# A change to a kernel

A Trainium2 kernel in raw Bass for eight cores. Each change is traced through the code before it is run; then its result is given, and at the end why.

## The inputs

The reference program's inputs, by name, type and shape, before any split over the cores:

~~~text
L0_attn_tokens: float32 [16, 2048, 1024]
L0_attn_norm_w: float32 [1024]
L0_attn_W_in: float32 [256, 1024]
L0_attn_b_in: float32 [256]
L0_attn_W_out: float32 [1024, 256]
L0_attn_b_out: float32 [1024]
L0_attn_W_skip: float32 [1024, 1024]
L0_attn_b_skip: float32 [1024]
L0_attn_log_decay: float32 [256]
L0_ffn_w1: float32 [4096, 1024]
L0_ffn_conv_w: float32 [4096, 1, 3]
L0_ffn_conv_b: float32 [4096]
L0_ffn_w2: float32 [1024, 4096]
L1_attn_wq: float32 [1024, 1024]
L1_attn_wk: float32 [1024, 1024]
L1_attn_wv: float32 [1024, 1024]
L1_attn_wo: float32 [1024, 1024]
L1_ffn_U1: float32 [1024, 256]
L1_ffn_V1: float32 [256, 4096]
L1_ffn_b1: float32 [4096]
L1_ffn_U2: float32 [4096, 256]
L1_ffn_V2: float32 [256, 1024]
L1_ffn_b2: float32 [1024]
~~~

## The kernel

This version passes the check below. Parts that the changes do not touch are left out, as marked.

~~~python
import contextlib
import numpy as np
import concourse.bass as bass
import concourse.mybir as mybir
from concourse.bass_utils import run_bass_kernel_spmd
F32 = mybir.dt.float32
BF16 = mybir.dt.bfloat16
F16 = mybir.dt.float16
FP8 = mybir.dt.float8e4
I16 = mybir.dt.int16
AF = mybir.ActivationFunctionType
ALU = mybir.AluOpType
AX = mybir.AxisListType
NCORE = 8
B, S, D = 16, 2048, 1024
BPC = B // NCORE
TOK = BPC * S
NT = TOK // 128
NW = TOK // 512
MAGIC = 1536.0
BIG = 1.0e30
XR = 12
XT = 14
class Own:
    def __init__(self, sem):
        self.sem, self.n = sem, 0
    def step(self):
        self.n += 1
        return self.sem, 1
    def last(self):
        return self.sem, self.n
class Signals:
    def __init__(self, nc, stk):
        def sem(name):
            return stk.enter_context(nc.semaphore(name))
        def sems(name, n):
            return [sem("%s%d" % (name, i)) for i in range(n)]
        self.own_v, self.own_g = sem("own_v"), sem("own_g")
# ... lines 39 to 45 stand in the diff
        self.w_load = sems("w_load", 8)
        self.v_out, self.c_out = sems("v_out", 2), sems("c_out", 2)
        self.v_in = sems("v_in", 6)
        self.w_read, self.w_done = sem("w_read"), sem("w_done")
        self.w_acc, self.w_tot, self.w_mean = sem("w_acc"), sem("w_tot"), sem("w_mean")
        self.x_aggr, self.x_small, self.x_norm = sem("x_aggr"), sem("x_small"), sem("x_norm")
        self.x_turn, self.x_take = sem("x_turn"), sem("x_take")
        self.y_mm, self.y_pre, self.y_ln = sem("y_mm"), sem("y_pre"), sem("y_ln")
        self.y_small, self.y_scaled, self.y_done = sem("y_small"), sem("y_scaled"), sem("y_done")
        self.a_up, self.a_u, self.a_scan = sem("a_up"), sem("a_u"), sem("a_scan")
        self.a_sb, self.a_skip = sem("a_sb"), sem("a_skip")
        self.q_mean, self.q_cen, self.q_max = sem("q_mean"), sem("q_cen"), sem("q_max")
        self.q_scale, self.q_z, self.q_int = sem("q_scale"), sem("q_z"), sem("q_int")
        self.q_turn, self.q_take = sem("q_turn"), sem("q_take")
        self.c_up, self.c_mid, self.c_tap = sem("c_up"), sem("c_mid"), sem("c_tap")
        self.c_silu, self.c_edge, self.c_ext = sem("c_silu"), sem("c_edge"), sem("c_ext")
        self.c_fold, self.c_maxT, self.c_qmax = sem("c_fold"), sem("c_maxT"), sem("c_qmax")
        self.c_rep, self.c_s2, self.c_qs = sem("c_rep"), sem("c_s2"), sem("c_qs")
        self.c_u, self.c_r, self.c_int = sem("c_u"), sem("c_r"), sem("c_int")
        self.c_down, self.c_pst, self.c_pv = sem("c_down"), sem("c_pst"), sem("c_pv")
        self.c_tl, self.c_res = sem("c_tl"), sem("c_res")
        self.e_v, self.e_g, self.e_s, self.e_p = sem("e_v"), sem("e_g"), sem("e_s"), sem("e_p")
# ... lines 68 to 75 left out
        self.o_pm, self.o_tl, self.o_x3 = sem("o_pm"), sem("o_tl"), sem("o_x3")
        self.f_p, self.f_pT, self.f_h = sem("f_p"), sem("f_pT"), sem("f_h")
        self.f_hs, self.f_q, self.f_qv, self.f_qs = sem("f_hs"), sem("f_q"), sem("f_qv"), sem("f_qs")
class Dram:
    def __init__(self, nc):
# ... lines 81 to 102 left out
        self.v1 = ext("f_v1d", [256, 4096])
        self.u2 = ext("f_u2d", [4096, 256])
        self.v2 = ext("f_v2d", [256, 1024])
# ... lines 106 to 109 left out
class Memory:
# ... lines 111 to 121 left out
    def common(self, stk):
        def sb(name, shape, dt):
            return stk.enter_context(self.nc.sbuf_tensor(name, shape, dt))
        self.ident = sb("ident", [128, 128], BF16)
        self.identf = sb("identf", [128, 128], F32)
        self.idh = sb("idh", [128, 128], F16)
# ... lines 128 to 167 left out
        def sb(name, shape, dt):
            return stk.enter_context(self.nc.sbuf_tensor(name, shape, dt))
# ... lines 170 to 204 left out
    def ffn(self, stk):
        def sb(name, shape, dt):
            return stk.enter_context(self.nc.sbuf_tensor(name, shape, dt))
# ... lines 208 to 210 left out
        self.czt = sb("c_zt", [128, 1024], F16)
# ... lines 212 to 219 left out
        ur = sb("c_ur", [128, 2, 4, 128], F16)
# ... lines 221 to 227 left out
        self.ve = sb("c_ve", [48, 9], F32)
# ... lines 229 to 235 left out
        self.xe = self.cxr[1][0:48]
        self.ze = self.uf[0][0:48].rearrange("p c t -> p (c t)").bitcast(F16)
# ... lines 238 to 246 left out
    def attention(self, stk):
        def sb(name, shape, dt):
            return stk.enter_context(self.nc.sbuf_tensor(name, shape, dt))
# ... lines 250 to 262 left out
        self.bzt = [sb("b_zt%d" % i, [128, 1024], F16) for i in range(2)]
        self.vg += [sb("b_vg%d" % i, [128, 16, 65], BF16) for i in range(3, 6)]
        self.pr.append(sb("b_pr1", [128, 4, 128], BF16))
# ... lines 266 to 270 left out
        self.pr += [sb("b_pr%d" % i, [128, 4, 128], BF16) for i in range(2, 6)]
        self.cx = [sb("b_cx%d" % i, [128, 16, 64], F32) for i in range(2)]
        self.prT = [sb("b_prT%d" % i, [128, 8, 128], BF16) for i in range(2)]
        self.psPP = ps("b_psPP", [128, 1024], F32)
        self.psP = [self.psPP[:, 512 * i:512 * (i + 1)] for i in range(2)]
        bank = ps("b_psX", [128, 512], F32)
        self.psP.append(ps("b_psP2", [128, 512], F32)[:])
        self.hpsT = self.psP[2].bitcast(BF16).rearrange("p (c t) -> p c t", c=8)
        self.psS = [ps("b_psS%d" % i, [128, 4, 128], F32) for i in range(2)]
        self.bpsT = ps("b_psT", [128, 8, 128], BF16)
        psA = ps("b_psA", [128, 512], F32)
        self.bpsX = bank[:].bitcast(F16).rearrange("p (c t) -> p c t", c=8)
        self.psA = [b[:, 0:260].rearrange("p (j d) -> p j d", j=4) for b in (psA, bank)]
    def tail(self, stk):
        def sb(name, shape, dt):
            return stk.enter_context(self.nc.sbuf_tensor(name, shape, dt))
        def ps(name, shape, dt):
            return stk.enter_context(self.nc.psum_tensor(name, shape, dt))
        self.u1 = sb("f_u1", [128, 8, 256], BF16)
        self.v1 = sb("f_v1", [128, 2, 4096], BF16)
        self.u2 = self.spare[:, 0:16384].bitcast(BF16).rearrange("p (c n) -> p c n", n=256)
# ... lines 292 to 314 stand in the diff
        self.fpsT = ps("f_psT", [128, 8, 128], BF16)
def x_loaded(n):
    return 32 * (n // XR) + 16
def x_stored(n):
    return 32 * (n // XR) + 32
def fx_base(slot):
    return 32 * len(range(slot, NT, XR)) if slot < XR else 0
def fx_loaded(n):
    return fx_base(n % XT) + 32 * (n // XT) + 16
def fx_stored(n):
    return fx_base(n % XT) + 32 * (n // XT) + 32
def r_loaded(n):
    return 32 * (n // 2) + 16
def r_stored(n):
    return 32 * (n // 2) + 32
def c_loaded(n):
    base = (128, 128, 128, 128, 512, 512, 64, 64)[n % 8]
    return base + 16 * (n // 8) + 16
class Pieces:
    def __init__(self, steps, slots, lag, loads, reads, rounds):
        self.steps, self.slots, self.lag = steps, slots, lag
# ... lines 336 to 364 left out
def load_piece(E, m, s, p, ring, src, j, first=()):
# ... lines 366 to 368 left out
        for sem, value in first:
            E.wait_ge(sem, value)
    elif p.steps[old][0] == "sum":
# ... lines 372 to 374 left out
    E.dma_start(out=ring[j % p.slots], in_=src[w][n]).then_inc(s.w_load[j % p.slots], 16)
# ... lines 376 to 383 left out
        E.activation(integers(st), st, AF.Identity, scale=rs[:, w:w + 1])._wait_ge(
            s.w_mean, mean[w]).then_inc(s.w_read, 1)
# ... lines 386 to 393 left out
def mean_sums(E, s, p, acc, n, no, w):
    E.reduce_sum(acc[:, 32:33], acc[:, 0:n], axis=AX.X)._wait_ge(
# ... lines 396 to 408 left out
def scan_sync(E, m, s, d):
# ... lines 410 to 412 left out
    def fetch(n):
        if n >= XR:
            E.wait_ge(s.xio[n % XR], x_stored(n - XR))
        E.dma_start(out=m.axs[n % XR][:], in_=x_t[n]).then_inc(s.xio[n % XR], 16)
    for n in range(4):
        fetch(n)
    E.dma_start(out=m.st_in[:], in_=d.w_in_t.rearrange("(c p) n -> p c n", p=128)).then_inc(
        s.ld_win, 16)
    for j in range(2):
        E.dma_start(out=m.st_sk[:, 4 * j:4 * j + 4, :], in_=wsk_r[:, 4 * j:4 * j + 4, :]).then_inc(
            s.ld_wsk[j], 16)
    E.dma_start(out=m.st_out[:], in_=d.w_out_t.rearrange("(c p) e -> p c e", p=128)).then_inc(
        s.ld_wout, 16)
    for n in range(4, 12):
        fetch(n)
    E.dma_start(out=m.cw[:], in_=d.conv_w[:]).then_inc(s.ld_conv, 16)
    E.dma_start(out=m.cb[:], in_=d.conv_b[:]).then_inc(s.ld_conv, 16)
    for n in range(NT + 4):
        if n >= 4 and n + 8 < NT:
            fetch(n + 8)
# ... lines 433 to 453 left out
        E.dma_start(out=dst, in_=src).then_inc(s.ld_const, 16)
# ... lines 455 to 478 left out
        E.dma_start(out=y_t[n], in_=m.axs[n % XR][:]).then_inc(s.xio[n % XR], 16)
# ... lines 480 to 710 left out
def measure_vector(E, m, s, own, i, k):
# ... lines 712 to 723 left out
    if i in (3, 5, 7, 9):
        t = (i - 3) // 2
        n = 4 * k + t
        E.reduce_max(sm[:, 0, t:t + 1], m.cxs[n % 4][:], axis=AX.X,
                     apply_absolute_value=True)._wait_ge(s.q_cen, n + 1).then_inc(s.q_max, 1)
def measure_gpsimd(E, m, s, own, i, k):
# ... lines 730 to 732 left out
        n = 4 * k + t
        x = m.cxs[n % 4]
        E.tensor_scalar(x[:], x[:], -1.0, mv[:, t, 0:1], ALU.mult, ALU.add)._wait_ge(
            s.q_mean, n + 1).then_inc(s.q_cen, 1)
    if i == 11:
        am, ve, rs, a, a7, rc, iv, _ = (sm[:, j, :] for j in range(8))
        if k >= 2:
            E.wait_ge(s.q_int, 4 * (k - 2) + 4)
        E.tensor_scalar(ve, mv[:, :, 1], 1e-5, None, ALU.add)._wait_ge(
            s.q_max, 4 * k + 4).then_inc(*own.step())
        E.tensor_tensor(rs, ve, m.expo[:, 0, :], ALU.pow)._wait_ge(*own.last()).then_inc(*own.step())
        E.tensor_tensor(a, am, rs, ALU.mult)._wait_ge(*own.last()).then_inc(*own.step())
        E.tensor_scalar(a7, a, 1e-5, 1.0 / 127.0, ALU.max, ALU.mult)._wait_ge(
            *own.last()).then_inc(*own.step())
        E.tensor_tensor(rc, a7, m.expo[:, 1, :], ALU.pow)._wait_ge(*own.last()).then_inc(*own.step())
        E.tensor_tensor(iv, rc, rs, ALU.mult)._wait_ge(*own.last()).then_inc(*own.step())
        E.tensor_scalar(iv, iv, -1.0, None, ALU.mult)._wait_ge(*own.last()).then_inc(s.q_scale, 1)
SLOTS = [(k, i) for k in range(NW + 2) for i in range(32)]
ROUNDING = {}
for _n in range(32):
    ROUNDING.setdefault(4 + _n // 2 if _n < 8 else _n, []).append(_n)
# ... lines 754 to 763 stand in the diff
    return (k, i - 1) if i else (k - 1, 31)
def ended(k, i, d):
    g = 32 * k + i - d - 47
    return g // 8 if g >= 0 and g % 8 == 0 and g // 8 < NT else None
def down_piece(k, i):
    g = 32 * (k - 1) + i - 8
    return g if 0 <= g < 32 * NW else None
def w2_places(k, i):
    if k or i == 13 or i > 29:
        return []
    first = 2 * i - (0 if i < 13 else 2)
    return [first, first + 1]
def sum_places(k, i):
    if k != NW - 1 or i < 4:
        return []
    first = (i - 4) + len([j for j in range(4, i) if j % 6 == 0])
    return [first, first + 1] if i % 6 == 0 else [first]
def round_place(k, i):
    c = 32 * (k - NW) + i - 3
    return c if 0 <= c <= 32 else None
def quant_times(i, first):
# ... lines 785 to 788 left out
    hi = t0 + 512 if w % 4 == 3 else t0 + 513
    return t0, lo, hi, 6 * w + (1 if w % 4 == 0 else 0)
def t_sources(d):
    return [[d.wq[nm][128 * c:128 * (c + 1), :] for c in range(8)] for nm in "qkvo"]
def ffn_sync(E, m, s, d):
    x_t, y_t = tiles(d.x1), tiles(d.x2)
    w_src, t_src = w_sources(d), t_sources(d)
    def fetch(n):
        E.wait_ge(s.q_z, n - 3)
        E.dma_start(out=m.cxs[n % 4][:], in_=x_t[n]).then_inc(s.tile_io[n % 4], 16)
    def fetch_residual(n):
        if n >= 2:
            E.wait_ge(s.tile_io[4 + n % 2], r_stored(n - 2))
        elif n:
            E.wait_ge(s.e_p, 1)
        E.dma_start(out=m.cxr[n % 2][:], in_=x_t[n]).then_inc(s.tile_io[4 + n % 2], 16)
    for n in range(24, NT):
        E.wait_ge(s.xio[n % XR], x_stored(n))
        if n >= 26:
            load_piece(E, m, s, W_FFN, m.w2_ring, w_src, n - 26)
# ... lines 809 to 814 stand in the diff
        E.dma_start(out=m.xe[r0:6 * w + 3, :], in_=d.x1[lo:t0 + 2, :]).then_inc(s.ld_edge, 16)
# ... lines 816 to 823 stand in the diff
                if c < 2:
                    E.wait_ge(s.y_mm, NT)
                load_piece(E, m, s, W_FFN, m.w2_ring, w_src, c + 6)
        t = ended(k, i, 3)
        if t is not None:
            E.wait_ge(s.c_res, t + 1)
            E.dma_start(out=y_t[t], in_=m.cxr[t % 2][:]).then_inc(s.tile_io[4 + t % 2], 16)
            if t + 2 < NT:
                fetch_residual(t + 2)
        if (k, i) == (NW - 1, 0):
            for j in range(6):
                first = [(s.q_z, NT - 3 + j)] if j < 4 else [(s.c_up, 32 * (NW - 1))]
                load_piece(E, m, s, W_SUM, m.t_ring, t_src, j, first)
        for c in sum_places(k, i):
            if c and c + 5 < 32:
                load_piece(E, m, s, W_SUM, m.t_ring, t_src, c + 5)
        if (k, i) == (NW, 0):
            for j in range(8):
                first = ([(s.w_read, W_SUM.read((30, 31, 26, 27, 28, 29)[j]))] if j < 6
                         else [(s.c_up, 32 * NW)])
                load_piece(E, m, s, W_RND, m.t_ring, t_src, j, first)
# ... lines 845 to 847 left out
        if k + 1 < NW and quant_times(i, 13) is not None:
            n = 4 * (k + 1) + quant_times(i, 13)
            if n + 4 < NT:
                fetch(n + 4)
# ... lines 852 to 858 left out
            fetch_residual(1)
def attn_fetch(E, m, s, d, k):
    x_t = d.x2.rearrange("(k s p) d -> k p s d", p=128, s=4)
    if k >= 2:
        E.wait_ge(s.q_z, NT + 4 * (k - 2) + 4)
    E.dma_start(out=m.bxs[k % 2], in_=x_t[k]).then_inc(s.tile_io[6 + k % 2], 16)
def ffn_scalar(E, m, s):
    def quantise(n):
        E.wait_ge(s.q_scale, n // 4 + 1)
        if n:
            E.wait_ge(s.q_int, n)
        E.activation(m.czt[:], m.cxs[n % 4][:], AF.Identity, bias=m.cmagic[:],
                     scale=m.csm[n // 4 % 2][:, 6, n % 4:n % 4 + 1]).then_inc(s.q_z, 1)
    E.wait_ge(s.ld_conv, 32)
    for n in range(4):
        quantise(n)
    for k, i in SLOTS:
        g = 32 * k + i
        if k < NW:
            E.activation(m.cv[i % 4][:], m.psH[i % 2][:], AF.Identity,
                         scale=m.cw[:, 1, i:i + 1])._wait_ge(s.c_up, g + 1).then_inc(s.c_mid, 1)
# ... lines 880 to 887 stand in the diff
            read_piece(E, m, s, W_FFN, m.w2_ring, m.w2_scr, m.f_acc, m.f_rs, F_MEAN, c)
        if 0 < g <= 32 * NW:
            silu(E, m, s, *before(k, i))
        for gl in rounded(*before(k, i)):
            if gl >= 2:
                E.wait_ge(s.c_int, gl - 1)
            E.activation(m.ur[gl % 2], m.uf[gl % 4][:], AF.Identity, bias=m.cmagic[:])._wait_ge(
                s.c_u, gl + 1).then_inc(s.c_r, 1)
        t = ended(k, i, 2)
        if t is not None:
            v = m.cpv[t % 2]
            if t:
                E.wait_ge(s.c_res, t)
            E.activation(m.ctl[:], m.psO[t % 2][:], AF.Identity, bias=v[:, 4:5],
                         scale=v[:, 3:4])._wait_ge(s.c_pv, t + 1).then_inc(s.c_tl, 1)
        for c in sum_places(k, i):
            if c < 32:
                if c < 2:
                    E.wait_ge(*((s.q_int, NT), (s.q_turn, NT))[c])
                read_piece(E, m, s, W_SUM, m.t_ring, m.t_scr, m.t_acc, m.t_rs, T_MEAN, c)
        c = round_place(k, i)
# ... lines 909 to 916 left out
                E.wait_ge(s.c_u, 32 * (k - 1))
            E.copy(m.s2rep[:], m.psR[:])._wait_ge(s.c_rep, k).then_inc(s.c_s2, 1)
def silu(E, m, s, k, i):
    if k >= 2:
        E.wait_ge(s.c_down, 32 * (k - 2) + 25 + i // 4)
    elif k:
        E.wait_ge(s.w_done, 64)
    elif i == 0:
        E.wait_ge(s.a_skip, NT)
        E.wait_ge(s.a_scan, 2 * NW)
    E.activation(m.h2[k % 2][:, i, 1:511], m.cv[i % 4][:, 1:511], AF.Silu, bias=m.cb[:, i:i + 1],
                 scale=m.f_mwc[:, 0:1])._wait_ge(s.c_tap, 32 * k + i + 1).then_inc(s.c_silu, 1)
def ffn_vector(E, m, s, own):
    def quantise(n):
        if n:
            E.wait_ge(s.q_turn, n)
        E.tensor_scalar(m.cxq[:], m.czt[:], -MAGIC, m.csm[n // 4 % 2][:, 4, n % 4:n % 4 + 1],
                        ALU.add, ALU.mult)._wait_ge(s.q_z, n + 1).then_inc(s.q_int, 1)
    def take(n):
        k, t = n // 4, n % 4
        if k >= 2:
# ... lines 938 to 944 stand in the diff
            E.bn_stats(m.ste[:, i, :], m.xe[:, 512 * i:512 * (i + 1)]).then_inc(*own.step())
# ... lines 946 to 953 stand in the diff
        E.tensor_copy(m.qeT[:], m.psX[:, :, 0:48])._wait_ge(s.e_p, 1).then_inc(s.e_v, 1)
    def edge_conv(j):
        bank = m.psO[j // 2][:, 512 * (j % 2):512 * (j % 2) + 384]
        if j >= 2:
            E.wait_ge(s.e_s, j)
        E.tensor_tensor(m.he, bank.rearrange("p (c e k) -> p c e k", c=8, k=3),
                        m.cw[:, :, 8 * j:8 * j + 8].rearrange("p k c -> p c k").unsqueeze(2)
                        .broadcast_to([128, 8, 16, 3]), ALU.mult)._wait_ge(
            s.e_p, 2 + j).then_inc(s.e_v, 1)
        E.reduce_sum(m.hs[j % 2], m.he, axis=AX.X)._wait_ge(s.e_v, 5 + 2 * j).then_inc(*own.step())
        E.scalar_tensor_tensor(m.hs[j % 2], m.hs[j % 2], m.f_mwc[:, 0:1],
                               m.cb[:, 8 * j:8 * j + 8].unsqueeze(2).broadcast_to([128, 8, 16]),
                               ALU.mult, ALU.add)._wait_ge(*own.last()).then_inc(s.e_v, 1)
    def taps(k, i):
        h, a = m.psH[i % 2], m.cv[i % 4]
        E.scalar_tensor_tensor(a[:, 1:511], h[:, 0:510], m.cw[:, 0, i:i + 1], a[:, 1:511],
                               ALU.mult, ALU.add)._wait_ge(s.c_mid, 32 * k + i + 1).then_inc(*own.step())
        E.scalar_tensor_tensor(a[:, 1:511], h[:, 2:512], m.cw[:, 2, i:i + 1], a[:, 1:511],
                               ALU.mult, ALU.add)._wait_ge(*own.last()).then_inc(s.c_tap, 1)
    def extremes(k, g):
# ... lines 974 to 988 left out
    def token_max(k):
# ... lines 990 to 992 left out
        E.reduce_max(q[:, 0, :], m.psX[:, 0:4, :], axis=AX.X)._wait_ge(
            s.c_maxT, k + 1).then_inc(*own.step())
        E.tensor_scalar(q[:, 1, :], q[:, 0, :], 1e-5, 1.0 / 127.0, ALU.max, ALU.mult)._wait_ge(
            *own.last()).then_inc(*own.step())
        E.reciprocal(q[:, 2, :], q[:, 1, :])._wait_ge(*own.last()).then_inc(s.c_qmax, 1)
    def settle(gl):
        k, n = gl // 32, gl % 32
        t, c = n // 8, 4 * (n % 8)
        E.tensor_scalar(m.h2[k % 2][:, c:c + 4, 128 * t:128 * (t + 1)], m.ur[gl % 2], -MAGIC, None,
                        ALU.add)._wait_ge(s.c_r, gl + 1).then_inc(s.c_int, 1)
    def tile_stats(n):
        o, v, bs = m.psO[n % 2], m.cpv[n % 2], m.cbst[2 + n % 2]
        if n >= 2:
            E.wait_ge(s.c_pst, n - 1)
        E.bn_stats(bs[:, 0, :], o[:, 0:512])._wait_ge(s.c_down, 8 * n + 8)
        E.bn_stats(bs[:, 1, :], o[:, 512:1024]).then_inc(*own.step())
        E.bn_aggr(v[:, 0:2], bs[:])._wait_ge(*own.last()).then_inc(s.c_pst, 1)
    def t_settle(c):
        settle_piece(E, m, s, W_RND, m.t_ring,
                     lambda w, n: m.tern["qkvo"[w]][:, n, :], c)
    for n in range(4):
        quantise(n)
        take(n)
# ... lines 1016 to 1032 stand in the diff
            settle_piece(E, m, s, W_FFN, m.w2_ring, lambda w, n: m.w2[:, n, :], c)
        t = ended(k, i, 1)
        if t is not None:
            tile_stats(t)
        for gl in rounded(*before(k, i)):
            settle(gl)
        if 0 < k < NW and i % 2 == 1 and i >= 3:
            extremes(k, i // 2 - 1)
        if k == 0:
            for g in EXT_AT.get(i, ()):
                extremes(0, g)
        if i == 0 and 1 <= k <= NW:
            extremes(k - 1, 15)
            fold(k - 1)
        if (k, i) == (NW, 0):
            for w in range(4):
                mean_sums(E, s, W_SUM, m.t_acc[w], 8, 3 + w, w)
                mean_close(E, s, own, m.psH[w % 2], m.t_mwc[:, w:w + 1], m.t_rs[:, w:w + 1], 8, 3 + w)
            E.tensor_scalar(m.cqk[:], m.t_mwc[:, 0:1], m.t_mwc[:, 1:2], 0.125, ALU.mult,
                            ALU.mult)._wait_ge(s.w_mean, 6).then_inc(s.w_mean, 1)
        c = round_place(k, i)
# ... lines 1054 to 1065 left out
        if (k, i) == (1, 20):
            E.memset(m.sel, 1.0)._wait_ge(s.e_p, 5)
            E.reduce_sum(m.og, m.identf[:].rearrange("p (a g) -> p g a", g=16), axis=AX.X).then_inc(
# ... lines 1069 to 1080 left out
def ffn_tensor(E, m, s):
    def turn(n):
        if n == 4:
            E.wait_ge(s.e_v, 4)
        elif n % 4 == 0 and n:
            E.wait_ge(s.c_qmax, n // 4 - 1)
        elif n:
# ... lines 1088 to 1102 left out
    def edge_turn():
        E.wait_ge(s.q_take, 4)
        E.wait_ge(s.e_v, 3)
# ... lines 1106 to 1108 left out
    def edge_up(h):
        bank = m.psO[h // 16][:, 512 * (h // 8 % 2):512 * (h // 8 % 2) + 384].rearrange(
            "p (c e) -> p c e", c=8)
        E.wait_ge(s.e_v, 4)
# ... lines 1113 to 1117 left out
    def down(gl):
# ... lines 1119 to 1121 left out
        if g == 0:
            if tile >= 2:
                E.wait_ge(s.c_tl, tile - 1)
            else:
                E.wait_ge(s.e_v, 7 + 4 * tile)
# ... lines 1127 to 1182 left out
def ffn_gpsimd(E, m, s, own):
    def edge_scales():
        ve = m.ve
        E.tensor_scalar(ve[:, 3:4], ve[:, 1:2], 1e-5, None, ALU.add)._wait_ge(
            s.e_v, 2).then_inc(*own.step())
        E.tensor_tensor(ve[:, 4:5], ve[:, 3:4], m.expo[0:48, 0, 0:1], ALU.pow)._wait_ge(
            *own.last()).then_inc(*own.step())
        E.tensor_tensor(ve[:, 5:6], ve[:, 2:3], ve[:, 4:5], ALU.mult)._wait_ge(
            *own.last()).then_inc(*own.step())
        E.tensor_scalar(ve[:, 6:7], ve[:, 5:6], 1e-5, 1.0 / 127.0, ALU.max, ALU.mult)._wait_ge(
            *own.last()).then_inc(*own.step())
        E.tensor_tensor(ve[:, 7:8], ve[:, 6:7], m.expo[0:48, 1, 0:1], ALU.pow)._wait_ge(
            *own.last()).then_inc(*own.step())
        E.tensor_tensor(ve[:, 8:9], ve[:, 7:8], ve[:, 4:5], ALU.mult)._wait_ge(
            *own.last()).then_inc(s.e_g, 1)
    def edges(k, c):
        if k >= 2:
            E.wait_ge(s.c_down, 32 * (k - 2) + 25 + c // 4)
        elif k:
# ... lines 1202 to 1238 left out
    for k, i in SLOTS:
        if (k, i) == (0, 6):
            edge_scales()
        if k == 0:
            for c in EDGE_AT.get(i, ()):
# ... lines 1244 to 1273 left out
def quant_vector(E, m, s, own, k, i):
# ... lines 1275 to 1284 left out
    if i in (3, 4, 5, 7):
        t = min(i - 3, 3)
        E.reduce_max(m.bsm[b][:, 0, t:t + 1], m.bxs[b][:, t, :], axis=AX.X,
                     apply_absolute_value=True)._wait_ge(s.q_cen, NT + 4 * k + t + 1).then_inc(s.q_max, 1)
# ... lines 1289 to 1315 left out
def bank_uses():
    uses = [("scale", 0, 0)]
    for u in USLOTS:
# ... lines 1319 to 1321 left out
        if k + 1 < NW and i == 9:
            uses.append(("scale", k + 1, 0))
    return uses
def bankx_uses():
    uses = [("turn", t) for t in range(4)]
    for u in USLOTS:
        k, i, q = u // 16, u % 16, u - 16 - 7
        if 0 <= q < NQ and in_bankx(q):
            uses.append(("weigh", q))
        if k < NW and 11 <= i < 15:
            uses.append(("turn", 4 * (k + 1) + i - 11))
# ... lines 1333 to 1345 left out
def wait_bank(E, s, use):
# ... lines 1347 to 1352 left out
    elif nm == "v":
# ... lines 1354 to 1357 left out
def wait_bankx(E, s, use):
# ... lines 1359 to 1364 left out
    elif kind == "turn":
# ... lines 1366 to 1455 left out
def head_close_small(E, m, s, own, n):
# ... lines 1457 to 1463 left out
    E.tensor_scalar(v[:, 4, n:n + 1], cl[:, n, 0:1], -1.0, v[:, 3, n:n + 1], ALU.mult, ALU.mult)._wait_ge(
        *own.last()).then_inc(s.o_pm, 1)
def head_leave(E, m, s, n):
# ... lines 1467 to 1469 left out
    E.activation(m.otl, m.psPP[:], AF.Identity, bias=v[:, 4, n:n + 1], scale=v[:, 3, n:n + 1])._wait_ge(
        s.o_pm, n + 1).then_inc(s.o_tl, 1)
# ... lines 1472 to 1512 left out
def attn_sync(E, m, s, d):
# ... lines 1514 to 1522 left out
    for u in USLOTS:
# ... lines 1524 to 1526 left out
        if 0 <= q < NQ and q % 4 == 3:
# ... lines 1528 to 1530 left out
            E.dma_start(out=ctx_v[seq][:, 128 * w:128 * (w + 1), :].rearrange(
                            "h (a g) d -> h a (g d)", g=16),
                        in_=m.cx[t % 2][:].rearrange("p g d -> p (g d)")).then_inc(s.c_out[t % 2], 16)
        if k < NW and i % 4 == 3:
            t = 4 * k + i // 4
            rows = d.v[128 * t:128 * (t + 1), :]
            E.wait_ge(s.b_vev, 8 * k + i // 2 + 1)
            E.dma_start(out=rows, in_=m.vtok[t % 2][:]).then_inc(s.v_out[t % 2], 16)
            if t >= 6:
                E.wait_ge(s.b_av, 4 * (t - 6) + 4)
            E.wait_ge(s.v_out[t % 2], 16 * (t // 2) + 16)
            E.dma_start(out=m.vg[t % 6][:, :, 0:64],
                        in_=rows.rearrange("(a g) (t d) -> t a g d", g=16, d=64)).then_inc(
                s.v_in[t % 6], 16)
        if u == 16 * (NW - 1):
            E.wait_ge(s.q_z, 2 * NT)
            for b in range(2):
                E.wait_ge(s.c_out[b], 16 * 8)
            for n in range(4):
                tail_fetch_c(E, m, s, d, n)
            for n in range(4):
                tail_fetch_x(E, m, s, d, n)
            for n in range(4, 8):
# ... lines 1554 to 1564 stand in the diff
    E.dma_start(out=m.fxs[n % XT][:], in_=tiles(d.x2)[n]).then_inc(s.xio[n % XT], 16)
def tail_fetch_c(E, m, s, d, n):
    E.dma_start(out=m.ocs[n % 8], in_=tiles(d.ctx)[n]).then_inc(s.tile_io[n % 8], 16)
def attn_scalar(E, m, s):
    def evict(nm, buf, k, i):
        h = i + 1
        if k >= 2:
            E.wait_ge(s.b_S, 16 * (k - 2) + 16)
        E.copy(buf[0:64, :, :, 8 * h:8 * (h + 1)],
               m.psP[BANK[nm, k, i] % 3][64:128, :].rearrange("p (s a g) -> p s g a", s=4, a=8))._wait_ge(
            s.b_pp, product_no(nm, k, i)).then_inc(s.b_ev_s, 1)
    def values(k, i):
        t, half = 4 * k + i // 4, i // 2 % 2
        if t >= 2:
            E.wait_ge(s.v_out[t % 2], 16 * (t // 2))
        E.activation(m.vtok[t % 2][:, 512 * half:512 * (half + 1)], m.psP[BANK["v", k, i] % 3],
                     AF.Identity, scale=m.bsm[k % 2][:, 7, t % 4:t % 4 + 1])._wait_ge(
            s.b_pp, product_no("v", k, i)).then_inc(s.b_vev, 1)
    def attend(q):
        k, t, g0 = q // 16, q % 16 // 4, 4 * (q % 4)
        col = 16 * t + g0
# ... lines 1586 to 1599 left out
    for u in USLOTS:
# ... lines 1601 to 1625 left out
        elif n is not None:
# ... lines 1627 to 1631 left out
def attn_vector(E, m, s, own):
# ... lines 1633 to 1639 left out
    def attend(q):
        k, t, g0 = q // 16, q % 16 // 4, 4 * (q % 4)
        col = 16 * t + g0
        E.reduce_max(m.mx4[q % 4][:], m.psS[q % 2][:], axis=AX.X)._wait_ge(
# ... lines 1644 to 1650 left out
    def weigh(q):
# ... lines 1652 to 1660 left out
        if t >= 2 and q % 4 == 0:
            E.wait_ge(s.c_out[t % 2], 16 * (t // 2))
# ... lines 1663 to 1707 left out
def attn_tensor(E, m, s):
# ... lines 1709 to 1751 left out
    def weigh(q):
# ... lines 1753 to 1756 left out
        elif q in PLAIN_BEFORE:
# ... lines 1758 to 1784 left out
            head_flip(E, m, s, i - 11)
        n = head(u, 7)
        if n is not None:
            head_turn(E, m, s, n)
        for half in range(2):
            n = head(u, half)
            if n is not None:
                head_multiply(E, m, s, n, half)
def attn_gpsimd(E, m, s, d, own):
    v1_r = d.v1.rearrange("(c p) f -> p c f", p=128)
    u2_r = d.u2.rearrange("(c p) n -> p c n", p=128)
    for u in USLOTS:
        k, i = u // 16, u % 16
        if k + 1 < NW:
            if i < 9:
                quant_gpsimd(E, m, s, own, k + 1, i)
            if i == 8:
                attn_group_scale(E, m, s, own, k + 1)
        if k == NW - 1 and i == 8:
            ctx_scales(E, m, s, own, 0)
        if u == 16 * NW:
# ... lines 1806 to 1817 stand in the diff
        n = head(u, 3)
        if n is not None:
            head_residual(E, m, s, n)
        n = head(u, 2)
        if n is not None:
            head_close_small(E, m, s, own, n)
        if head_measured(u) == 2 * HEAD - 1:
            ctx_scales(E, m, s, own, 1)
def ctx_maxima(E, m, s, n):
    k, t = n // 4, n % 4
    if k >= 3:
        E.wait_ge(s.o_tl, 4 * (k - 3) + 4)
    E.reduce_max(m.osm[k % 3][:, 0, t:t + 1], m.ocs[n % 8], axis=AX.X,
                 apply_absolute_value=True)._wait_ge(s.tile_io[n % 8], c_loaded(n)).then_inc(s.o_max, 1)
def ctx_squares(E, m, s, n, dump):
    k, t = n // 4, n % 4
    E.wait_ge(s.tile_io[n % 8], c_loaded(n))
    E.activation(dump, m.ocs[n % 8], AF.Square, accum_out=m.osm[k % 3][:, 1, t:t + 1])._wait_ge(
        s.o_ss, n).then_inc(s.o_ss, 1)
def ctx_scales(E, m, s, own, k):
    am, ss, r2, a, a7, rc, iv, osc, osc2 = (m.osm[k % 3][:, j, :] for j in range(9))
# ... lines 1839 to 1885 left out
def tail_bank_uses():
    uses = []
    for g in TSLOTS:
        if 0 <= g < 32 * NW:
            uses.append(("hidden", g))
# ... lines 1891 to 1896 left out
def wait_tail_bank(E, s, use):
    n = TBANK[use] - 3
    if n >= 0:
        kind, no = TBANK_AT[n]
        E.wait_ge(s.f_hs if kind == "hidden" else s.f_pT, no + 1)
# ... lines 1902 to 1904 left out
def tail_sync(E, m, s, d):
# ... lines 1906 to 1911 left out
    for g in TSLOTS:
# ... lines 1913 to 1919 left out
        for n in range(8, NT - 4):
            if 32 * (n // 4 - 1) - 38 + 5 * (n % 4) == g:
                E.wait_ge(s.o_z, n - 3)
                tail_fetch_c(E, m, s, d, n + 4)
    for n in range(NT - XT, NT):
        E.wait_ge(s.xio[n % XT], fx_stored(n))
def tail_scalar(E, m, s):
    def quantise(n):
# ... lines 1928 to 1930 left out
        E.activation(m.ozt[:], m.ocs[n % 8], AF.Identity, bias=m.cmagic[:],
                     scale=m.osm[k % 3][:, 6, t:t + 1])._wait_ge(s.o_small, k + 1).then_inc(s.o_z, 1)
    def leave(n):
        v = m.opm[n % 2]
        if n:
            E.wait_ge(s.o_x3, n)
        E.activation(m.otl, m.fpsO[:], AF.Identity, bias=v[:, 4:5], scale=v[:, 3:4])._wait_ge(
            s.o_pm, n + 1).then_inc(s.o_tl, 1)
    def norm(n):
        v = m.fpv[n % 2]
        if n >= 2:
            E.wait_ge(s.x_turn, NT + n - 1)
        E.activation(m.fxn[n % 2][:], m.fxs[n % XT][:], AF.Identity, bias=v[:, 4:5],
                     scale=v[:, 3:4])._wait_ge(s.x_small, NT + n + 1).then_inc(s.x_norm, 1)
    def hidden(g):
        if g >= 8:
            E.wait_ge(s.f_q, g - 7)
        E.activation(m.fhs[g % 8][:], m.fpsH[TBANK["hidden", g] % 3][:], AF.Gelu_apprx_tanh,
                     bias=m.b1[:, g % 32:g % 32 + 1])._wait_ge(s.f_h, g + 1).then_inc(s.f_hs, 1)
    def ranks(k):
        if k >= 2:
            E.wait_ge(s.y_mm, NT + 4 * (k - 2) + 4)
        E.copy(m.qT[k % 2][:, 1, :], m.psQ[:, 1, :])._wait_ge(s.f_q, 32 * k + 32).then_inc(s.f_qs, 1)
    def rescale(n):
        o, y = m.fpo[n % 2], m.ob[n % 2]
# ... lines 1956 to 1963 stand in the diff
                E.wait_ge(s.ld_const, 112)
            hidden(g)
        for c in ranked(g):
            if c % 32 == 31:
                ranks(c // 32)
        n = due(g, OUT + 4)
        if n is not None:
            rescale(n)
        n = begun(g, 15)
        if n is not None:
            norm(n)
        n = begun(g, 10)
        if n is not None:
            leave(n)
        n = begun(g, 0)
        if n is not None:
            quantise(n)
        n = measured(g)
        if n is not None:
            if n >= 12:
                E.wait_ge(s.o_small, n // 4 - 2)
            ctx_squares(E, m, s, n, m.osq[:])
def tail_vector(E, m, s, own):
    def settle(n):
        if n:
            E.wait_ge(s.o_turn, n)
        E.tensor_scalar(m.oxq[:], m.ozt[:], -MAGIC, None, ALU.add)._wait_ge(
# ... lines 1991 to 1995 left out
    def close(n, half):
        v, bs = m.opm[n % 2], m.fbst[4 + n % 2]
# ... lines 1998 to 2004 left out
    def stats(n):
        bs, v, x = m.fbst[n % 2], m.fpv[n % 2], m.fxs[n % XT]
# ... lines 2007 to 2010 left out
        E.bn_aggr(v[:, 0:2], bs[:])._wait_ge(*own.last()).then_inc(s.x_aggr, 1)
    def accept(n):
        k, t = n // 4, n % 4
        if k >= 2:
            E.wait_ge(s.f_p, 2 * k - 2)
        E.tensor_copy(m.fxnT[k % 2][:, :, 128 * t:128 * (t + 1)], m.fpsT[:])._wait_ge(
            s.x_turn, NT + n + 1).then_inc(s.x_take, 1)
    def low(k, i):
        if k >= 2:
            E.wait_ge(s.f_h, 32 * (k - 1))
        E.tensor_copy(m.pT[k % 2][:, i, :], m.fpsH[TBANK["low", 2 * k + i] % 3][:])._wait_ge(
            s.f_p, 2 * k + i + 1).then_inc(s.f_pT, 1)
    def ranks(k):
        if k >= 2:
            E.wait_ge(s.y_mm, NT + 4 * (k - 2) + 4)
        E.tensor_copy(m.qT[k % 2][:, 0, :], m.psQ[:, 0, :])._wait_ge(
            s.f_q, 32 * k + 32).then_inc(s.f_qv, 1)
    def add_bias(n):
        y, o, bs = m.ob[n % 2], m.fpo[n % 2], m.fbst[2 + n % 2]
        if n >= 2:
# ... lines 2031 to 2036 stand in the diff
            s.y_pre, 1)
        E.bn_stats(bs[:, 0, :], y[:, 0:512])._wait_ge(s.y_pre, NT + n + 1)
        E.bn_stats(bs[:, 1, :], y[:, 512:1024]).then_inc(*own.step())
        E.bn_aggr(o[:, 0:2], bs[:])._wait_ge(*own.last()).then_inc(s.y_ln, 1)
    attention_over(E, s)
    for g in TSLOTS:
        for c in ranked(g):
            if c % 32 == 31:
                ranks(c // 32)
        n = due(g, OUT + 1)
        if n is not None:
            add_bias(n)
        n = begun(g, 17)
        if n is not None:
            accept(n)
        n = begun(g, 13)
        if n is not None:
            stats(n)
        for half in (1, 0):
            n = begun(g, 7 + half)
# ... lines 2057 to 2069 left out
def tail_tensor(E, m, s):
    def flip(n):
        wait_turned(E, s, ("flip", n))
        E.wait_ge(s.o_int, n - HEAD + 1)
        for c in range(8):
            ins = E.transpose(m.fpsT[:, c, :], m.oxq[:, 128 * c:128 * (c + 1)], m.ident[:])
# ... lines 2076 to 2093 left out
    def low(k, i):
        if i == 0:
            E.wait_ge(s.x_take, NT + 4 * k + 4)
        wait_tail_bank(E, s, ("low", 2 * k + i))
        for c in range(8):
            ins = E.matmul(m.fpsH[TBANK["low", 2 * k + i] % 3][:], m.u1[:, c, 128 * i:128 * (i + 1)],
                           (m.fxnT[k % 2] if k else m.bxqT[1])[:, c, :], start=(c == 0), stop=(c == 7))
        ins.then_inc(s.f_p, 1)
    def hidden(g):
        k, i = g // 32, g % 32
        if i == 0:
            E.wait_ge(s.f_pT, 2 * k + 2)
        wait_tail_bank(E, s, ("hidden", g))
        for c in range(2):
            ins = E.matmul(m.fpsH[TBANK["hidden", g] % 3][:], m.v1[:, c, 128 * i:128 * (i + 1)],
                           m.pT[k % 2][:, c, :], start=(c == 0), stop=(c == 1))
        ins.then_inc(s.f_h, 1)
    def rank(g):
        k, i = g // 32, g % 32
        if g == 0:
            E.wait_ge(s.o_tl, 4)
# ... lines 2115 to 2120 stand in the diff
                           start=(i == 0), stop=(i == 31))
# ... lines 2122 to 2127 stand in the diff
        if n + 10 < NT:
            E.wait_ge(s.o_tl, n + 11)
        else:
            E.wait_ge(s.y_pre, NT + n)
        for half in range(2):
            for c in range(2):
                ins = E.matmul(m.fpsO[:, 512 * half:512 * (half + 1)],
                               m.qT[k % 2][:, c, 128 * t:128 * (t + 1)],
                               m.v2[:, c, 512 * half:512 * (half + 1)], start=(c == 0), stop=(c == 1))
        ins.then_inc(s.y_mm, 1)
# ... lines 2138 to 2146 stand in the diff
        n = due(g, OUT)
        if n is not None:
            outer(n)
        n = begun(g, 16)
        if n is not None:
            turn(n)
        for half in (1, 0):
            n = begun(g, 6 + half)
            if n is not None:
                multiply(n, half)
        n = begun(g, 3)
        if n is not None:
            flip(n)
        for k, i in lows(g):
            if k + i == 0:
                E.wait_ge(s.ld_low, 16)
            low(k, i)
def tail_gpsimd(E, m, s, own):
    def close(n):
        v, sm, t = m.opm[n % 2], m.osm[n // 4 % 3], n % 4
        E.tensor_scalar(v[:, 2:3], v[:, 1:2], sm[:, 8, t:t + 1], 1e-5, ALU.mult, ALU.add)._wait_ge(
# ... lines 2168 to 2172 left out
        E.tensor_scalar(v[:, 4:5], v[:, 0:1], -1.0, v[:, 3:4], ALU.mult, ALU.mult)._wait_ge(
            *own.last()).then_inc(s.o_pm, 1)
# ... lines 2175 to 2178 left out
    def small(n):
        v = m.fpv[n % 2]
# ... lines 2181 to 2186 left out
    def finish(n):
        o = m.fpo[n % 2]
# ... lines 2189 to 2229 left out
    own = Own(s.own_v)
# ... lines 2231 to 2240 left out
    own = Own(s.own_g)
# ... lines 2242 to 2307 left out
def kernel(**inputs):
# ... lines 2309 to 2313 left out
    for ci in range(NCORE):
        m = {k: g[k] for ks in _KEYS.values() for k in ks}
        m["x"] = xs[ci]
        in_maps.append(m)
    res = run_bass_kernel_spmd(nc, in_maps, core_ids=list(range(NCORE)))
    return np.concatenate([r["y"].reshape(BPC, S, D) for r in res.results],
                          axis=0).reshape(B, S, D)
~~~

## The check

Each version is built for the chip and then run in the instruction-level simulator with its race detector on. The run must end, and the outputs must be finite and agree with the reference within bounds. A version can fail by a data race, a semaphore race, a deadlock, NaN or inf, wrong values, a read of memory that it has not written, or a refusal by the build. The simulator fills memory that was never written with NaN and refuses most reads of bytes that still belong to an earlier tile.

## Change 1, to the kernel above

~~~diff
--- before.py
+++ after.py
@@ -39,7 +39,8 @@
         self.con_v, self.con_s, self.con_g = sem("con_v"), sem("con_s"), sem("con_g")
         self.ld_const, self.ld_win, self.ld_wout = sem("ld_const"), sem("ld_win"), sem("ld_wout")
         self.ld_wsk = sems("ld_wsk", 2)
-        self.ld_low, self.ld_up, self.ld_rank = sem("ld_low"), sem("ld_up"), sem("ld_rank")
+        self.ld_low, self.ld_v2 = sem("ld_low"), sem("ld_v2")
+        self.ld_up, self.ld_rank = sems("ld_up", 4), sems("ld_rank", 4)
         self.ld_conv, self.ld_edge, self.ld_mask = sem("ld_conv"), sem("ld_edge"), sem("ld_mask")
         self.xio = sems("xio", XT)
         self.tile_io = sems("tile_io", 8)
@@ -292,23 +293,23 @@
         self.v2 = sb("f_v2", [128, 2, 1024], BF16)
         self.b1 = sb("f_b1", [128, 32], F32)
         self.b2rep = sb("f_b2rep", [128, 1024], F32)
+        self.ozt = sb("o_zt", [128, 1024], F16)
+        self.oxq = sb("o_xq", [128, 1024], BF16)
+        self.osq = sb("o_sq", [128, 1024], BF16)
+        self.fbst = [sb("f_bst%d" % i, [128, 2, 6], F32) for i in range(6)]
+        self.fpv = [sb("f_pv%d" % i, [128, 5], F32) for i in range(2)]
+        self.fpo = [sb("f_po%d" % i, [128, 5], F32) for i in range(2)]
+        self.opm = [sb("o_pm%d" % i, [128, 6], F32) for i in range(2)]
+        self.pT = [sb("f_pT%d" % i, [128, 2, 512], BF16) for i in range(2)]
         self.fxs = self.cxs + [sb("f_xs%d" % i, [128, 1024], F32) for i in range(4, XT)]
         self.fxn = [sb("f_xn%d" % i, [128, 1024], BF16) for i in range(2)]
         self.fxnT = [sb("f_xnT%d" % i, [128, 8, 512], BF16) for i in range(2)]
-        self.pT = [sb("f_pT%d" % i, [128, 2, 512], BF16) for i in range(2)]
         self.fhs = [sb("f_hs%d" % i, [128, 512], BF16) for i in range(8)]
         self.qT = [sb("f_qT%d" % i, [128, 2, 512], BF16) for i in range(2)]
         self.ob = [sb("f_ob%d" % i, [128, 1024], F32) for i in range(2)]
-        self.fbst = [sb("f_bst%d" % i, [128, 2, 6], F32) for i in range(6)]
-        self.fpv = [sb("f_pv%d" % i, [128, 5], F32) for i in range(2)]
-        self.fpo = [sb("f_po%d" % i, [128, 5], F32) for i in range(2)]
-        self.ozt = sb("o_zt", [128, 1024], F16)
-        self.oxq = sb("o_xq", [128, 1024], BF16)
         self.cqT = [self.spare[:, 16384 + 2048 * i:16384 + 2048 * (i + 1)].bitcast(BF16).rearrange(
             "p (c m) -> p c m", c=8) for i in range(2)]
-        self.osq = sb("o_sq", [128, 1024], BF16)
         self.otl = self.spare[:, 20480:24576].bitcast(F32)
-        self.opm = [sb("o_pm%d" % i, [128, 6], F32) for i in range(2)]
         self.fpsH = [ps("f_psH%d" % i, [128, 512], F32) for i in range(3)]
         self.psQ = ps("f_psQ", [128, 2, 512], F32)
         self.fpsO = ps("f_psO", [128, 1024], F32)
@@ -754,10 +755,7 @@
 EDGE_AT = {}
 for _c in range(0, 32, 4):
     EDGE_AT.setdefault(max(_c + 1, 4 * (_c // 8) + 16), []).append(_c)
-EXT_AT = {}
-for _g in range(15):
-    _slot = max(_i for _i in EDGE_AT if 4 * (_g // 2) in EDGE_AT[_i])
-    EXT_AT.setdefault(max(2 * _g + 3, _slot + 1), []).append(_g)
+EXT_AT = {_g + 17: (_g,) for _g in range(15)}
 def rounded(k, i):
     return [32 * (k - 1) + n for n in ROUNDING.get(i, ())] if 0 <= k - 1 < NW else []
 def before(k, i):
@@ -809,6 +807,8 @@
     for n in range(20, 24):
         E.wait_ge(s.xio[n % XR], x_stored(n))
     E.wait_ge(s.y_done, NT)
+    for n in range(4):
+        fetch(n + 4)
     E.wait_ge(s.e_v, 1)
     for w in range(NW):
         t0, lo, hi, r0 = edge_rows(w)
@@ -816,8 +816,6 @@
         E.dma_start(out=m.xe[6 * w + 3:6 * w + 3 + hi - t0 - 510, :],
                     in_=d.x1[t0 + 510:hi, :]).then_inc(s.ld_edge, 16)
     fetch_residual(0)
-    for n in range(4):
-        fetch(n + 4)
     for k, i in SLOTS:
         for c in w2_places(k, i):
             if c + 6 < len(W_FFN.steps):
@@ -880,8 +878,8 @@
         if (k, i) == (0, 8):
             E.activation(m.ze, m.xe, AF.Identity, bias=m.cmagic[0:48],
                          scale=m.ve[:, 8:9])._wait_ge(s.e_g, 1).then_inc(s.e_s, 1)
-        if k == 0 and i % 4 == 2 and 14 <= i < 30:
-            j = (i - 14) // 4
+        if k == 0 and i % 4 == 3 and 15 <= i < 31:
+            j = (i - 15) // 4
             E.activation(m.edge[:, 8 * j:8 * j + 8, :], m.hs[j % 2], AF.Silu)._wait_ge(
                 s.e_v, 6 + 2 * j).then_inc(s.e_s, 1)
         for c in w2_places(k, i):
@@ -938,7 +936,7 @@
             E.wait_ge(s.c_up, 32 * (k - 1))
         E.tensor_copy(m.cxqT[k % 2][:, :, 128 * t:128 * (t + 1)], m.psX[:])._wait_ge(
             s.q_turn, n + 1).then_inc(s.q_take, 1)
-    def edge_measure():
+    def edge_centre():
         ve = m.ve
         E.wait_ge(s.ld_edge, 256)
         for i in range(2):
@@ -946,8 +944,7 @@
         E.bn_aggr(ve[:, 0:2], m.ste[:])._wait_ge(*own.last()).then_inc(*own.step())
         E.tensor_scalar(m.xe, m.xe, ve[:, 0:1], None, ALU.subtract)._wait_ge(
             *own.last()).then_inc(*own.step())
-        E.reduce_max(ve[:, 2:3], m.xe, axis=AX.X, apply_absolute_value=True)._wait_ge(
-            *own.last()).then_inc(s.e_v, 1)
+        return own.last()
     def edge_turn():
         E.tensor_scalar(m.qe, m.ze, -MAGIC, m.ve[:, 6:7], ALU.add, ALU.mult)._wait_ge(
             s.e_s, 1).then_inc(s.e_v, 1)
@@ -1016,17 +1013,20 @@
     for k, i in SLOTS:
         if (k, i) == (0, 0):
             E.memset(m.xe, 0.0)._wait_ge(s.y_done, NT).then_inc(s.e_v, 1)
-        if (k, i) == (0, 6):
-            edge_measure()
         if (k, i) == (0, 8):
             edge_turn()
-        if k == 0 and i % 4 == 2 and 14 <= i < 30:
-            edge_conv((i - 14) // 4)
         if (k, i) == (0, 13):
             mean_sums(E, s, W_FFN, m.f_acc[1], 32, 2, 1)
             mean_close(E, s, own, m.psR, m.f_mwc[:, 1:2], m.f_rs[:, 1:2], 32, 2)
         if k < NW:
             taps(k, i)
+        if (k, i) == (0, 5):
+            own_edge = edge_centre()
+        if (k, i) == (0, 6):
+            E.reduce_max(m.ve[:, 2:3], m.xe, axis=AX.X, apply_absolute_value=True)._wait_ge(
+                *own_edge).then_inc(s.e_v, 1)
+        if k == 0 and i % 4 == 2 and 14 <= i < 30:
+            edge_conv((i - 14) // 4)
         for c in w2_places(k, i):
             if c == 26:
                 E.wait_ge(s.y_mm, NT)
@@ -1554,11 +1554,11 @@
                 tail_fetch_c(E, m, s, d, n)
         if u == 16 * NW:
             E.wait_ge(s.o_z, 4)
-            for n in range(8, 12):
-                tail_fetch_c(E, m, s, d, n)
             E.wait_ge(s.b_S, 16 * (NW - 1))
             E.dma_start(out=m.b1[:], in_=d.b1[:]).then_inc(s.ld_const, 16)
             E.dma_start(out=m.b2rep[:], in_=d.b2[:].broadcast_to([128, 1024])).then_inc(s.ld_const, 16)
+        if u >= 16 * NW and u % 4 == 2 and u < 16 * (NW + 1):
+            tail_fetch_c(E, m, s, d, 8 + (u - 16 * NW) // 4)
 def tail_fetch_x(E, m, s, d, n):
     if n >= XT:
         E.wait_ge(s.xio[n % XT], fx_stored(n - XT))
@@ -1806,12 +1806,15 @@
             E.wait_ge(s.b_S, 16 * (NW - 1))
             E.wait_ge(s.b_pp, 24 * NW)
             E.dma_start(out=m.u1[:], in_=d.u1.rearrange("(c p) n -> p c n", p=128)).then_inc(s.ld_low, 16)
-            for j in range(2):
-                E.dma_start(out=m.v1[:, :, 2048 * j:2048 * (j + 1)],
-                            in_=v1_r[:, :, 2048 * j:2048 * (j + 1)]).then_inc(s.ld_up, 16)
-                E.dma_start(out=m.u2[:, 16 * j:16 * (j + 1), :],
-                            in_=u2_r[:, 16 * j:16 * (j + 1), :]).then_inc(s.ld_rank, 16)
-            E.dma_start(out=m.v2[:], in_=d.v2.rearrange("(c p) f -> p c f", p=128)).then_inc(s.ld_rank, 16)
+        j = (u - 16 * NW) // 2 - 1
+        if u % 2 == 0 and 0 <= j < 4:
+            E.dma_start(out=m.v1[:, :, 1024 * j:1024 * (j + 1)],
+                        in_=v1_r[:, :, 1024 * j:1024 * (j + 1)]).then_inc(s.ld_up[j], 16)
+        elif u % 2 == 0 and 4 <= j < 8:
+            E.dma_start(out=m.u2[:, 8 * (j - 4):8 * (j - 3), :],
+                        in_=u2_r[:, 8 * (j - 4):8 * (j - 3), :]).then_inc(s.ld_rank[j - 4], 16)
+        elif u % 2 == 0 and j == 8:
+            E.dma_start(out=m.v2[:], in_=d.v2.rearrange("(c p) f -> p c f", p=128)).then_inc(s.ld_v2, 16)
         n = head(u, 4)
         if n is not None:
             head_small(E, m, s, own, n)
@@ -1956,8 +1959,6 @@
         E.activation(y[:], y[:], AF.Identity, bias=o[:, 4:5], scale=o[:, 3:4])._wait_ge(
             s.y_small, NT + n + 1).then_inc(s.y_scaled, 1)
     attention_over(E, s)
-    for t in range(NT - 2, NT):
-        E.wait_ge(s.c_out[t % 2], 16 * (t // 2) + 16)
     for g in TSLOTS:
         if 0 <= g < 32 * NW:
             if g == 0:
@@ -2031,6 +2032,8 @@
             E.wait_ge(s.y_done, NT + n - 1)
         if n == 0:
             E.wait_ge(s.ld_const, 112)
+            for t in range(NT - 2, NT):
+                E.wait_ge(s.c_out[t % 2], 16 * (t // 2) + 16)
         E.wait_ge(s.y_mm, NT + n + 1)
         E.tensor_tensor(y[:, 0:512], m.fpsO[:, 0:512], m.b2rep[:, 0:512], ALU.add)
         E.tensor_tensor(y[:, 512:1024], m.fpsO[:, 512:1024], m.b2rep[:, 512:1024], ALU.add).then_inc(
@@ -2115,6 +2118,8 @@
         elif i == 0:
             E.wait_ge(s.f_qv, k)
             E.wait_ge(s.f_qs, k)
+        if g < 32 and g % 8 == 0:
+            E.wait_ge(s.ld_rank[g // 8], 16)
         E.wait_ge(s.f_hs, g + 1)
         for c in range(2):
             ins = E.matmul(m.psQ[:, c, :], m.u2[:, i, 128 * c:128 * (c + 1)], m.fhs[g % 8][:],
@@ -2122,6 +2127,8 @@
         ins.then_inc(s.f_q, 1)
     def outer(n):
         k, t = n // 4, n % 4
+        if n == 0:
+            E.wait_ge(s.ld_v2, 16)
         if t == 0:
             E.wait_ge(s.f_qv, k + 1)
             E.wait_ge(s.f_qs, k + 1)
@@ -2138,9 +2145,8 @@
     attention_over(E, s)
     for g in TSLOTS:
         if 0 <= g < 32 * NW:
-            if g == 0:
-                E.wait_ge(s.ld_up, 32)
-                E.wait_ge(s.ld_rank, 48)
+            if g < 32 and g % 8 == 0:
+                E.wait_ge(s.ld_up[g // 8], 16)
             hidden(g)
         for c in ranked(g):
             rank(c)
~~~

### Trace

1. Hunks in order, with what each touches.
- Signals: `ld_up` and `ld_rank` become lists of four, `ld_v2` is new; 3 semaphores become 10, so 7 more.
- Tail memory: same tensors, new order. `ozt, oxq, osq, fbst, fpv, fpo, opm, pT` now precede `fxs`; `ob` is last among the SBUF tensors.
- `EXT_AT`: now `{g + 17: (g,)}`.
- `ffn_sync`: `fetch(4..7)` moves ahead of the `e_v` wait and the edge loads.
- `ffn_scalar`: the edge Silu moves from slots 14, 18, 22, 26 to 15, 19, 23, 27.
- `ffn_vector`: edge centring goes to (0,5) after the taps, its maximum to (0,6) after the taps; `edge_conv` goes after the taps.
- `attn_sync`: loads of ctx tiles 8..11 are spread over slots.
- `attn_gpsimd`: weight loads are split and spread.
- Tail: the `c_out` wait goes from scalar start to `add_bias(0)` on vector; the weight waits are per piece.

2. Semaphore budget. The printed names sum to roughly 120, and lines 68 to 75 can hold a few dozen. Seven more remains below the 256 on the core that the Trainium skill's overview gives, of which some are reserved. Any left-out line that used `s.ld_up` as a single semaphore cannot be judged; the printed users are all converted.

3. Could `EXT_AT` read edge columns too early? `EDGE_AT` gives c=0,4 at 16; 8,12 at 20; 16,20 at 24; 24 at 28; 28 at 29. The old slot was max(2g+3, edge slot+1): g=0..3 gave 17, g=4 gave 21, g=8 gave 25, g=12 gave 29, g=14 gave 31. The new slots are 17..20, 21, 25, 29, 31. g=5,6,7 move from 21 to 22, 23, 24, and g=13 from 29 to 30. No slot is earlier. Channel 29 (g=14) gets its Silu at slot 30, before 31. g=15 still runs at (1,0) ahead of `fold(0)`. The dict values are tuples and `EXT_AT.get(i, ())` iterates them. Order is kept.

4. `fetch(4..7)` waits `q_z` >= 1..4. Those come from scalar's first four `quantise`, which depend on tiles 0..3, on `q_scale`, on vector's first three `quantise` and on tensor's first two turns. Could one of them need a sync action now placed later? The old next wait was `e_v` >= 1, whose memset at (0,0) follows `quantise(3)` on vector, itself waiting `q_z` 4. So `q_z` 4 already had to arrive without the edge loads or `fetch_residual(0)`. There is no cycle. The slot `cxs[n%4]` is overwritten only after scalar read tile n, and its centring and maximum precede `q_scale`. The DRAM rows of tiles 4..7 are ordered by the `x_stored` waits for 20..31, which cover all twelve slots.

5. Edge centring. `E.memset(m.xe, 0.0)` raises `e_v` to 1; `edge_centre` waits `ld_edge` 256 and chains through `own`. It returns `own.last()`, a pair (semaphore, value) fixed at slot 5. In between, `taps(0,6)` adds an own step, and other vector steps may too. Can the later `reduce_max` be met by the wrong increment? `own_v` is raised by vector alone, and the Trainium skill's PSUM page states that the VectorE queue is strict FIFO; the sequence numbers are cumulative. The second tap also waits a value above the captured one. The old value is met only once the subtract has counted.
The `e_v` numbers hold: memset 1, maximum 2 (what `edge_scales` waits), `edge_turn` 3 and 4, `edge_conv(j)` 5+2j and 6+2j. At slot 6 gpsimd waits for `e_v` 2, which now also needs `taps(0,6)`, hence scalar slot 6 and `c_up`. Scalar needs `e_g` at slot 8. `own_edge` is assigned at i=5 and used at i=6 of the same function, so Python has it.

6. `edge_conv` and Silu. At slot 14 vector does the taps first, needing `c_mid` 15 from scalar slot 14, then `edge_conv(0)`. Scalar slot 15 issues `c_mid` 16 and waits `e_v` 6, from vector slot 14: forward only. `edge_conv(2)` at slot 22 waits `e_s` 2 (ze is 1, Silu 0 is 2, at slot 15). `edge_conv(3)` at 26 waits `e_s` 3, from slot 19. The buffer `hs[j%2]` is therefore free. The last Silu, at 27, gives `e_s` 5; gpsimd takes c=24 at 28. For j=0 Silu is at 15 and edges at 16. Vector's taps at slot 15 wait on `c_mid` 16, which precedes the Silu on scalar, and the Silu needs `e_v` 6 from vector slot 14. No cycle.

7. ctx loads. u=130, 134, 138, 142 give n=8, 9, 10, 11 with NW=8; the bound `u < 144` stops there. `weigh` with q = u-23 must reach q=127, so USLOTS reaches 150 and every load is issued. `E.wait_ge(s.o_z, 4)` still precedes them at u=128, so `ocs[0..3]` are free after quantise 0..3. Tiles 8..11 lie in sequence 0, whose stores are covered by `c_out` 16*8 on both buffers at u=112. Does attention need tile 8? The printed head measures up to `2 * HEAD - 1`, and `ctx_scales(.., 1)` fits HEAD=4, so tile 7 is its last. Closed.

8. Weight loads. `j = (u - 128)//2 - 1`: u=128 gives -1; u=130..136 give 0..3; u=138..144 give 4..7; u=146 gives 8. All are within USLOTS, after the `b_S` and `b_pp` waits on the same gpsimd queue. v1 pieces are 4 x 1024 columns = 4096; u2 pieces are 4 x 8 = 32 chunks, matching the `[128, 32, 256]` view.
Reads: `hidden(g)` uses columns 128i, so eight i per piece; the wait `ld_up[g // 8]` at g=0, 8, 16, 24 precedes each. `rank(g)` reads `u2[:, i, :]`, with the wait on `ld_rank[g // 8]` placed before the matmuls. `outer(0)` waits `ld_v2`. Each semaphore receives a single DMA, so 16 means landed, as the DMA page requires. For g>=32 the pieces have already been waited on by the same engine.

9. The `c_out` wait. `cx` is read by the last two ctx stores while the tail may write the same bytes. Scalar no longer waits; vector waits 256 for t=30 and 31 (16*15+16) before its first `ob` write. That is safe if only `ob` overlies `cx`.
Sizes: u1 4096, v1 16384, v2 4096, b1 128, b2rep 4096 total 28800 bytes, with about 10.4 KiB of moved small tensors next, then fxs 40960, fxn 4096, fxnT 16384, fhs 8192, qT 4096, ob 8192. `ob` thus occupies the last 8 KiB, near offset 110 KiB of the tail. In attention, `cx` stands late, followed only by `prT` at 4 KiB. Its absolute offset cannot be formed because lines 250 to 270 are partly left out.
Could `fhs` or `qT` also lie on it? They are written before `add_bias(0)` without that wait. The printed lines neither show nor exclude it. Scalar's later writes to `ob` (`rescale`) follow `y_small`, hence `add_bias`.

10. Other shifted tails. `ozt`, `oxq`, `osq`, `pT` now lie where early `fxs` tiles lay. Tail scalar, vector and tensor start after `attention_over`. Printed early loads before it, `tail_fetch_x` for n=0..3, go into `cxs`, which does not move; u1, v1, v2, b1 and b2rep keep their offsets. The first waits of `tail_sync` for `fxs[4..]` are left out. The total size is unchanged apart from padding.

11. Weighing. Counts, pieces and slot orders close. The riskiest access is the first `ob` write over `cx`, closed by `E.wait_ge(s.c_out[t % 2], 16 * (t // 2) + 16)` in `add_bias`; the residual doubt is whether a tile written earlier overlies `cx`, which could be a data race. The reordering places `ob` last and fits that wait, so a pass is the forecast.

Verdict before the run: it passes the check (chance of passing: 75 in 100).

### Result

The version passed the check. It also gave the right result on a Trainium2 chip.

## Why change 1 passed

A near version failed with a semaphore race:

~~~text
SemaphoreRace: PE (I-20961) waits for semaphore $111 ld_up >= 16, which can be met by Pool (I-25322) (incremented it to 16) and also by Pool (I-25338) (incremented it to 64): on hardware the wait may pass after either.
~~~

From that version to this one:

~~~diff
--- before.py
+++ after.py
@@ -40,5 +40,6 @@
         self.ld_const, self.ld_win, self.ld_wout = sem("ld_const"), sem("ld_win"), sem("ld_wout")
         self.ld_wsk = sems("ld_wsk", 2)
-        self.ld_low, self.ld_up, self.ld_rank = sem("ld_low"), sem("ld_up"), sem("ld_rank")
+        self.ld_low, self.ld_v2 = sem("ld_low"), sem("ld_v2")
+        self.ld_up, self.ld_rank = sems("ld_up", 4), sems("ld_rank", 4)
         self.ld_conv, self.ld_edge, self.ld_mask = sem("ld_conv"), sem("ld_edge"), sem("ld_mask")
         self.xio = sems("xio", XT)
@@ -1809,10 +1810,10 @@
         if u % 2 == 0 and 0 <= j < 4:
             E.dma_start(out=m.v1[:, :, 1024 * j:1024 * (j + 1)],
-                        in_=v1_r[:, :, 1024 * j:1024 * (j + 1)]).then_inc(s.ld_up, 16)
+                        in_=v1_r[:, :, 1024 * j:1024 * (j + 1)]).then_inc(s.ld_up[j], 16)
         elif u % 2 == 0 and 4 <= j < 8:
             E.dma_start(out=m.u2[:, 8 * (j - 4):8 * (j - 3), :],
-                        in_=u2_r[:, 8 * (j - 4):8 * (j - 3), :]).then_inc(s.ld_rank, 16)
+                        in_=u2_r[:, 8 * (j - 4):8 * (j - 3), :]).then_inc(s.ld_rank[j - 4], 16)
         elif u % 2 == 0 and j == 8:
-            E.dma_start(out=m.v2[:], in_=d.v2.rearrange("(c p) f -> p c f", p=128)).then_inc(s.ld_rank, 16)
+            E.dma_start(out=m.v2[:], in_=d.v2.rearrange("(c p) f -> p c f", p=128)).then_inc(s.ld_v2, 16)
         n = head(u, 4)
         if n is not None:
@@ -2119,5 +2120,5 @@
             E.wait_ge(s.f_qs, k)
         if g < 32 and g % 8 == 0:
-            E.wait_ge(s.ld_rank, 2 * g + 16)
+            E.wait_ge(s.ld_rank[g // 8], 16)
         E.wait_ge(s.f_hs, g + 1)
         for c in range(2):
@@ -2128,5 +2129,5 @@
         k, t = n // 4, n % 4
         if n == 0:
-            E.wait_ge(s.ld_rank, 80)
+            E.wait_ge(s.ld_v2, 16)
         if t == 0:
             E.wait_ge(s.f_qv, k + 1)
@@ -2146,5 +2147,5 @@
         if 0 <= g < 32 * NW:
             if g < 32 and g % 8 == 0:
-                E.wait_ge(s.ld_up, 2 * g + 16)
+                E.wait_ge(s.ld_up[g // 8], 16)
             hidden(g)
         for c in ranked(g):
~~~

The change cuts the v1 load into four DMAs and the u2 load into four, and lets the tensor engine start on the first piece. It could most easily have broken at the wait for a single piece. It holds because each piece has its own semaphore: `.then_inc(s.ld_up[j], 16)` is met by `E.wait_ge(s.ld_up[g // 8], 16)` before `hidden(g)` at g = 0, 8, 16, 24; likewise `ld_rank[j - 4]`, and `ld_v2` before `outer(0)`. Each of these semaphores gets 16 once, so 16 can only mean that its own piece has landed.

The near version put all four v1 pieces on one `ld_up` and waited `2 * g + 16`, that is 16, 32, 48, 64. Its message says PE's wait for >= 16 can be met by the Pool DMA that took the count to 16 and also by the one that took it to 64: the fourth piece could supply the count while the first is still in flight. The message gives the checker's rule. The Trainium skill's DMA page gives the chip's: DMAs finish independently, and two in flight on one semaphore let a wait pass before the earlier has landed. `ld_rank` with `2 * g + 16` had the same pattern, while its wait for 80, the total, counts all five loads; the message names only `ld_up`.

The trace in hindsight. Step 8 decided it: "Each semaphore receives a single DMA, so 16 means landed". The count "3 semaphores become 10, so 7 more" of step 1, which step 2 uses, is right: `ld_low, ld_up, ld_rank` (3) become `ld_low`, `ld_v2` and two lists of four, 1 + 1 + 4 + 4 = 10, so 7 does hold. Step 7 guessed HEAD = 4 and the range of USLOTS; step 9 left open whether `fhs` or `qT` also overlies `cx`, because attention's layout is partly left out; step 10 lacked `tail_sync`'s first waits. The pass shows that none of these did harm in the simulator, and the right result on the chip shows no harm in that run.

To carry over. When one DMA load is split so that a reader may start on the first piece, check that each piece waited for alone while others may be in flight has a semaphore that none of those in flight with it shares; rising thresholds below the total, on one that pieces in flight together share, do not say which piece has landed.
